# A change to a kernel

A Trainium2 kernel in raw Bass. Each change is traced through the code before it is run; then its result is given, and at the end why.

## The inputs

The reference program's inputs, by name, type and shape:

~~~text
x: float32 [128, 128, 128]
adj: float32 [128, 128]
L0_gnn_Wg0: float32 [128, 128]
L0_gnn_bg0: float32 [128]
L0_gnn_Wg1: float32 [128, 128]
L0_gnn_bg1: float32 [128]
L0_gnn_Wih: float32 [4, 512, 128]
L0_gnn_Whh: float32 [4, 512, 128]
L0_gnn_bih: float32 [4, 512]
L0_gnn_bhh: float32 [4, 512]
L1_gnn_W: float32 [128, 384]
L2_gnn_W1: float32 [256, 128]
L2_gnn_b1: float32 [256]
L2_gnn_g1: float32 [256]
L2_gnn_be1: float32 [256]
L2_gnn_W2: float32 [128, 256]
L2_gnn_b2: float32 [128]
L2_gnn_g2: float32 [128]
L2_gnn_be2: float32 [128]
L3_gnn_W: float32 [3, 128, 128]
L3_gnn_bias: float32 [128]
~~~

## The kernel

This version passes the check below. Parts that the changes do not touch are left out, as marked.

~~~python
from contextlib import ExitStack
import concourse.bass as bass
from concourse import mybir
ALU = mybir.AluOpType
ACT = mybir.ActivationFunctionType
AX = mybir.AxisListType
F32 = mybir.dt.float32
F32R = mybir.dt.float32r
BF16 = mybir.dt.bfloat16
P = 128
EPS = 1e-5
MASKED = -1e30
LANES = 3
LB = 8
LC = LB * P
HALF = LC // 2
GB = 4
# ... lines 18 to 24 stand in the diff
load_0 load_1 load_2 load_3 load_4 load_5 load_6 load_7 load_8 load_9 load_10 load_11 load_12 load_13 load_14
load_15
"""
PE_ORDER = """
gcn0_0 gcn0_1 gcn1_0 gcn1_1 gcn2_0 gcn2_1 gcn3_0 gcn3_1 lstm0_0 lstm1_0 lstm0_1 lstm1_1 gcn0_2 lstm2_0 gcn1_2
# ... lines 30 to 161 left out
def wait_if(eng, sem, value):
    if not (isinstance(value, int) and value <= 0):
        eng.wait_ge(sem, value)
def gnn_stack(nc, x_sbd, adj, adjT, Wg0, bg0, Wg1, bg1, WihT, WhhT, bih, bhh, Wqkv, W1T, b1, g1, be1,
              W2T, b2, g2, be2, W3, bias3, out_tbd):
    B = x_sbd.shape[1]
    UNITS = B // LB
    GROUPS = B // GB
    STEPS = lstm_steps()
# ... lines 171 to 179 left out
        for at, (what, n, unit) in enumerate(order):
            do(at, what, n, unit, unit % LANES, unit // LANES)
    def groups(eng, order, do, pairs=2):
        for head in range(2 * pairs):
            for what, part, late in order:
                if head >= late:
                    do(what, part, head - late, (head - late) % 2)
        with eng.Fori(pairs, GROUPS // 2) as i:
            for head in range(2):
                for what, part, late in order:
                    do(what, part, i * 2 + (head - late), (head - late) % 2)
        for head in range(GROUPS, GROUPS + max(late for _, _, late in order)):
            for what, part, late in order:
                if late > head - GROUPS:
                    do(what, part, head - late, (head - late) % 2)
# ... lines 195 to 208 left out
    with ctx:
        def sb(name, cols, dt=F32):
            return ctx.enter_context(nc.sbuf_tensor(name, [P, cols], dt))
        def sem(name):
            return ctx.enter_context(nc.semaphore(name))
        def lane_sems(name):
            return [sem(f"{name}_{s}") for s in range(LANES)]
        banks = ctx.enter_context(nc.psum_tensor("banks", [P, 8, 512], F32))
        xs_all = sb("x_all", B * P)
        consts = sb("consts", 1024)
        mask = sb("mask", GC, BF16)
        ident_bf = sb("ident_bf", P, BF16)
        class Area:
            def __init__(self, whole, at=0):
                self.whole, self.at = whole, at
            def take(self, cols):
                self.at += cols
                assert self.at <= self.whole.shape[1], (self.at, self.whole.shape)
                return self.whole[:, self.at - cols:self.at]
        def pair(pool, cols):
            return (pool.take(cols), pool.take(cols))
        def cut(hl, a, b):
            return (hl[0][:, a:b], hl[1][:, a:b])
        c = Area(consts)
        ident = c.take(P)
        out_bias = c.take(1)
        lstm_bias = c.take(SKIPS * 4)
        bias_parts = c.take(2 * SKIPS * 4)
        minus_half = c.take(2 * LB)
# ... lines 238 to 244 stand in the diff
        ones_sq = c.take(P)
        wqkv_r = pair(Area(sb("wqkv_rounded", 2 * 3 * P, F32R)), 3 * P)
        early = ExitStack()
        r = Area(early.enter_context(nc.sbuf_tensor("early_rounded", [P, LANES * 4 * LC + 2 * (7 * 4 + 3) * P + 4 * P],
                                                    F32R)))
        order = list(range(1, LANES)) + [0]
        mid_h = {lane: (pair(r, LC), pair(r, LC)) for lane in order}
# ... lines 252 to 273 left out
        w1_r = pair(kept_r, 2 * P)
        hatT_r = pair(kept_r, P)
        assert kept_r.whole.shape[1] + 14 * P <= (LANES - 1) * 4 * LC
        kept = Area(sb("kept_scratch", 14 * P + GROUPS * 18))
        raw2 = {"w1": kept.take(2 * P), "w2": kept.take(2 * P), "w3": kept.take(3 * P), "hatT": kept.take(P),
                "adjk": kept.take(3 * P)}
        nadj, nadjT, diag = kept.take(P), kept.take(P), kept.take(P)
        splits2 = [("w1", w1_r), ("hatT", hatT_r)]
        bn1_stats = kept.take(GROUPS * 2 * 6)
        bn2_stats = kept.take(GROUPS * 6)
# ... lines 284 to 298 stand in the diff
        mix_f = [f3.take(GB * 3 * P) for _ in range(2)]
        z_f, oT_f = f3.take(GC), f3.take(GC)
        y3 = [f3.take(GC) for _ in range(2)]
        y4 = [f3.take(GC) for _ in range(2)]
        x3_f = [f3.take(GC) for _ in range(4)]
        o_f = [f3.take(GC) for _ in range(2)]
        x2_back = [f3.take(GC) for _ in range(2)]
# ... lines 306 to 308 left out
        weights_in, lstm_weights_in, lstm_weights_lo = sem("weights_in"), sem("lstm_weights_in"), sem("lstm_weights_lo")
        late_weights_in = sem("late_weights_in")
        ident_zero, ident_one = sem("ident_zero"), sem("ident_one")
        weights_hi, weights_lo = sem("weights_hi"), sem("weights_lo")
        rowsum_product = sem("rowsum_product")
        rows_zero, rows_hi, rows_made, consts_made = sem("rows_zero"), sem("rows_hi"), sem("rows_made"), sem("consts_made")
        pow_ready = sem("pow_ready")
        ones_made = sem("ones_made")
# ... lines 317 to 331 left out
        def mm3(pe, out, wt, mv, start=True, stop=True):
            pe.matmul(out, wt[0], mv[0], start=start, stop=False)
            pe.matmul(out, wt[1], mv[0], start=False, stop=False)
            return pe.matmul(out, wt[0], mv[1], start=False, stop=stop)
        def each_batch(ap):
            return ap.unsqueeze(1).broadcast_to([P, LB // 2, P])
        def f32(ap):
            return ap.bitcast(F32)
        def by_batch(ap, n):
            return ap.rearrange("q (b t) -> q b t", b=n)
# ... lines 342 to 347 left out
        def turned(ap):
            return ap.rearrange("q (b t) -> q t b", b=LB // 2)
        def windows(ap, step):
            p, t, half, nw, _ = step
# ... lines 352 to 369 left out
        def ln_cols(s, nb):
            t = small[s]
            st = t[:, 0:6 * nb].rearrange("q (b k) -> q b k", k=6)
            rest = [t[:, 6 * LB + j * LB:6 * LB + j * LB + nb] for j in range(6)]
            return st, rest
        def ln_statistics(dve, y, s, nb, work, base, done, negate=False):
# ... lines 376 to 378 left out
            ins.then_inc(work, 1)
            dve.wait_ge(work, base + 1)
            nc.vector.tensor_tensor(d, st[:, :, 1], st[:, :, 4], ALU.subtract)
            nc.vector.scalar_tensor_tensor(out=m2, in0=st[:, :, 2], scalar=P * EPS, in1=st[:, :, 5],
                                           op0=ALU.add, op1=ALU.add).then_inc(work, 1)
            dve.wait_ge(work, base + 2)
            nc.vector.scalar_tensor_tensor(out=q, in0=d, scalar=0.25, in1=d, op0=ALU.mult, op1=ALU.mult)
            nc.vector.scalar_tensor_tensor(out=mean, in0=d, scalar=-0.5 if negate else 0.5, in1=st[:, :, 4],
                                           op0=ALU.mult, op1=ALU.subtract if negate else ALU.add).then_inc(work, 1)
            dve.wait_ge(work, base + 3)
            nc.vector.scalar_tensor_tensor(out=var, in0=m2, scalar=1.0 / P, in1=q,
                                           op0=ALU.mult, op1=ALU.add).then_inc(done, 1)
        def ln_moments(pool, s, nb, work, base, done):
            st, (d, m2, q, mean, var, half) = ln_cols(s, nb)
            pool.wait_ge(work, base + 1)
            nc.gpsimd.tensor_tensor(d, st[:, :, 1], st[:, :, 4], ALU.subtract)
            nc.gpsimd.tensor_tensor(m2, st[:, :, 2], st[:, :, 5], ALU.add).then_inc(work, 1)
            pool.wait_ge(work, base + 2)
            nc.gpsimd.tensor_tensor(half, d, minus_half[:, 0:nb], ALU.mult)
# ... lines 398 to 404 stand in the diff
            st, _ = ln_cols(s, nb)
            for b in range(nb):
                ins = nc.vector.bn_stats(st[:, b, :], y[:, b * P:(b + 1) * P])
            return ins
        def ln_rstd(s, nb):
            _, (_, _, _, _, var, rstd) = ln_cols(s, nb)
            return nc.gpsimd.tensor_tensor(rstd, var, minus_half[:, 0:nb], ALU.pow)
        def ln_apply(dst, y, s, nb):
            _, (_, _, _, mean, _, rstd) = ln_cols(s, nb)
            for b in range(nb):
                ins = nc.vector.tensor_scalar(dst[:, b * P:(b + 1) * P], y[:, b * P:(b + 1) * P],
                                              mean[:, b:b + 1], rstd[:, b:b + 1], ALU.subtract, ALU.mult)
            return ins
        def late_cols(u):
            t = late_small[:, u * 24 * GB:(u + 1) * 24 * GB]
# ... lines 420 to 435 stand in the diff
        late_hi, late_lo = sem("late_hi"), sem("late_lo")
        x2_hi, x2_lo, agg_sums, agg_kept, agg_hi, agg_lo = (sem("x2_hi"), sem("x2_lo"), sem("agg_sums"),
                                                            sem("agg_kept"), sem("agg_hi"), sem("agg_lo"))
        w1_sums, bn1_done = sem("w1_sums"), sem("bn1_done")
        bn_work_done, bn_var, bn_rstd = sem("bn_work_done"), sem("bn_var"), sem("bn_rstd")
        aggb_hi, aggb_lo, w1b_sums, hid_kept = sem("aggb_hi"), sem("aggb_lo"), sem("w1b_sums"), sem("hid_kept")
        w2_sums, z_kept, bn2_done = sem("w2_sums"), sem("z_kept"), sem("bn2_done")
        z_scaled, z_turned, y3_made, y4_made = sem("z_scaled"), sem("z_turned"), sem("y3_made"), sem("y4_made")
        late_work, late_var, late_rstd, shift4 = sem("late_work"), sem("late_var"), sem("late_rstd"), sem("shift4")
        x3_kept, mixed, mixes_kept = sem("x3_kept"), sem("mixed"), sem("mixes_kept")
        w3_sums, w3_kept, o_turned = sem("w3_sums"), sem("w3_kept"), sem("o_turned")
# ... lines 447 to 454 stand in the diff
            return xs_all[:, bass.ds(g * n, n)]
        def batches_of(unit):
            return slice(unit * LB, (unit + 1) * LB)
        block = ctx.enter_context(nc.Block())
        @block.sync
        def _(sp):
            def load(dst, src, sem=weights_in):
                sp.dma_start(dst, src).then_inc(sem, 16)
# ... lines 463 to 468 left out
            def do(at_event, what, n, unit, lane, rr):
# ... lines 470 to 476 left out
            for dst, src in ((raw2["w1"], W1T), (raw2["w2"], W2T), (raw2["w3"], W3), (nadj, adj), (nadjT, adjT)):
                sp.dma_start(dst, src).then_inc(late_weights_in, 16)
            sp.dma_start(out_bias, bias3.unsqueeze(1)).then_inc(late_weights_in, 16)
# ... lines 480 to 483 left out
            def rows(g):
# ... lines 485 to 512 left out
        def _(pool):
# ... lines 514 to 521 left out
            for n, (name, (hi, lo)) in enumerate(splits[:3]):
                pool.wait_ge(weights_hi, n + 1)
                nc.gpsimd.tensor_tensor(lo, raw[name], f32(hi), ALU.subtract).then_inc(weights_lo, 1)
            pool.wait_ge(pow_ready, 1)
            ORDER = order_of(POOL_ORDER)
            def do(at_event, what, n, unit, lane, rr):
# ... lines 528 to 531 left out
                if what == "cast":
                    src, dst, view = state_parts(n, lane)
                    pool.wait_ge(states[lane], rr * NSTEP + n + 1)
                    nc.gpsimd.tensor_copy(view(dst[0]), view(src)).then_inc(states_hi[lane], 1)
# ... lines 536 to 540 left out
            for k, (comp, sign) in enumerate(((ALU.is_equal, 1), (ALU.is_gt, 1), (ALU.is_gt, -1))):
                nc.gpsimd.affine_select(out=raw2["adjk"][:, k * P:(k + 1) * P], in_=nadjT, compare_op=comp, fill=0.0,
# ... lines 543 to 545 left out
            def do(what, part, g, place):
                if what == "copy":
                    wait_if(pool, x_turned, g)
                    nc.gpsimd.tensor_copy(xg, xcols(g)).then_inc(xg_copied, 1)
                    if isinstance(g, int) and g == 0:
                        prepare()
# ... lines 552 to 571 stand in the diff
            def split_late_weights():
# ... lines 573 to 579 stand in the diff
            pool.wait_ge(bn_var, 2)
            nc.gpsimd.tensor_tensor(bn_work[:, 8:9], bn_work[:, 6:7], minus_half[:, 0:1], ALU.pow)\
              .then_inc(bn_rstd, 1)
            def do(what, part, g, place):
                pool.wait_ge(late_var, g + 1)
                wait_if(pool, out_ready, g - 5)
                wait_if(pool, x3_kept, min(g - 1, GROUPS) if isinstance(g, int) else g - 1)
                _, _, _, mean, var, rstd = late_cols(place % 2)
                lo = GB if isinstance(g, int) and g >= GROUPS else 0
                hi = GB if isinstance(g, int) and g < 4 else 2 * GB
# ... lines 590 to 592 left out
                if hi == GB:
                    nc.gpsimd.memset(shift_cols[:, (place % 2) * GB:(place % 2) * GB + GB], 0.0).then_inc(shift4, 1)
                else:
                    nc.gpsimd.tensor_tensor(shift_cols[:, (place % 2) * GB:(place % 2) * GB + GB],
                                            mean[:, GB:2 * GB], rstd[:, GB:2 * GB], ALU.mult).then_inc(shift4, 1)
# ... lines 598 to 605 left out
        def _(act):
            def copy(dst, src):
                return nc.scalar.activation(dst, src, ACT.Copy)
# ... lines 609 to 625 left out
            def do(at_event, what, n, unit, lane, rr):
# ... lines 627 to 629 left out
                if what == "gcn":
                    for half in range(2):
                        cols = slice(half * HALF, (half + 1) * HALF)
# ... lines 633 to 642 left out
                if what == "gates":
                    step = STEPS[n]
                    cols = step_cols(step)
                    if n:
                        act.wait_ge(states[lane], rr * NSTEP + n)
                    for j, gate in enumerate(step[4]):
                        act.wait_ge(gate_sums[lane], rr * NGATE + gate_at[n] + j + 1)
                        at = (step[0] - 1) * 4 + gate
                        nc.scalar.activation(gate_f[lane][gate][:, 0:cols],
                                             bank(bank_set("lstm", n, unit), gate)[:, 0:cols],
                                             ACT.Tanh if gate == G else ACT.Sigmoid,
                                             bias=lstm_bias[:, at:at + 1]).then_inc(gates_open[lane], 1)
                if what == "tanh":
                    cols = step_cols(STEPS[n])
# ... lines 657 to 660 left out
            def do(what, part, g, place):
                if what == "turned":
                    act.wait_ge(x_turned, g + 1)
                    wait_if(act, v_sums, g)
                    copy(xT_r[0], banks[:, 4, :]).then_inc(xT_hi, 1)
                    if isinstance(g, int) and g == 1:
                        act.wait_ge(adjk_made, 3)
                        act.wait_ge(hat_turned, 1)
                        for name, (hi, _) in splits2:
# ... lines 670 to 706 stand in the diff
                for m in range(2):
                    act.wait_ge(w1b_sums, g * 2 + m + 1)
                    wait_if(act, w2_sums, g - 1)
                    nc.scalar.activation(hid_f[u][m], banks[:, 2 * u + m, :], ACT.Relu, bias=bn_work[:, 14 + m:15 + m],
                                         scale=bn_work[:, 10 + m:11 + m]).then_inc(hid_kept, 1)
            def second_sums(i, u):
                g = i * 2 + u
                act.wait_ge(w2_sums, g + 1)
                copy(xcols(g), banks[:, 4 + u, :]).then_inc(z_kept, 1)
# ... lines 716 to 728 left out
            def do(what, part, g, place):
                if what == "scaled":
                    wait_if(act, z_turned, g)
                    nc.scalar.activation(z_f, xcols(g), ACT.Identity, bias=bn_work[:, 14:15],
                                         scale=bn_work[:, 10:11]).then_inc(z_scaled, 1)
# ... lines 734 to 742 left out
                if what == "norm":
                    act.wait_ge(shift4, g + 5)
                    wait_if(act, out_stored[place % 2], (g - place % 2) * 8)
                    _, _, _, _, _, rstd = late_cols(place % 2)
                    for b in range(GB):
                        at = (place % 2) * GB + b
                        ins = nc.scalar.activation(o_f[place % 2][:, b * P:(b + 1) * P],
                                                   y4[place % 2][:, b * P:(b + 1) * P], ACT.Identity,
                                                   bias=shift_cols[:, at:at + 1], scale=rstd[:, GB + b:GB + b + 1])
                    ins.then_inc(out_ready, 1)
            late_groups(act, [("norm", 0, 6), ("sums", 0, 4), ("scaled", 0, 0), ("mixed", 0, 3), ("mixed", 1, 3), ("mixed", 2, 3),
                              ("mixed", 3, 3)], do)
        @block.vector
        def _(dve):
# ... lines 757 to 776 left out
            def do(at_event, what, n, unit, lane, rr):
                if what == "gcn":
                    for half in range(2):
                        cols = slice(half * HALF, (half + 1) * HALF)
# ... lines 781 to 795 left out
                if what == "cell":
                    step = STEPS[n]
                    p, t, _, _, gates = step
                    cols = step_cols(step)
# ... lines 800 to 812 left out
                if what == "hidden":
# ... lines 814 to 820 left out
                    nc.vector.tensor_tensor(view(src), like_windows(gate_f[lane][O], step),
                                            like_windows(gate_f[lane][G], step), ALU.mult).then_inc(states[lane], 1)
                if what == "low":
                    src, dst, view = state_parts(n, lane)
# ... lines 825 to 827 left out
                if what == "residual":
                    for half in range(2):
                        cols = slice(half * HALF, (half + 1) * HALF)
                        dve.wait_ge(h_turned[lane], rr * 2 + half + 1)
                        nc.vector.tensor_tensor(h_f[lane][:, cols], x_in[lane][:, cols],
                                                bank(bank_set(what, n, unit), half), ALU.add)\
# ... lines 834 to 836 left out
                    ln_statistics(dve, h_f[lane], lane, LB, norm_work[lane], rr * 5 + 2, variances[lane])
                if what == "norm":
                    dve.wait_ge(rstds[lane], rr + 1)
                    ln_apply(xcols(unit, LC), h_f[lane], lane, LB).then_inc(x1_kept[lane], 1)
# ... lines 841 to 848 stand in the diff
            nc.vector.tensor_tensor(nadjT, nadjT, ident, ALU.add).then_inc(hat_work_done, 1)
            dve.wait_ge(hat_work_done, 1)
            nc.vector.tensor_reduce(out=hat_work[:, 0:1], in_=nadj, axis=AX.X, op=ALU.add)
            nc.vector.tensor_reduce(out=hat_work[:, 1:2], in_=nadjT, axis=AX.X, op=ALU.add)
            nc.vector.tensor_tensor(diag, nadj, ident, ALU.mult).then_inc(hat_work_done, 1)
            dve.wait_ge(hat_work_done, 2)
            nc.vector.tensor_reduce(out=hat_work[:, 2:3], in_=diag, axis=AX.X, op=ALU.add)
            nc.vector.tensor_tensor(hat_work[:, 3:4], hat_work[:, 0:1], hat_work[:, 1:2], ALU.add)\
              .then_inc(hat_work_done, 1)
            dve.wait_ge(hat_work_done, 3)
            nc.vector.tensor_tensor(hat_work[:, 4:5], hat_work[:, 3:4], hat_work[:, 2:3], ALU.subtract)\
              .then_inc(hat_work_done, 1)
            def do(what, part, g, place):
# ... lines 862 to 936 stand in the diff
                ins = nc.vector.bn_aggr(bn_work[:, 2 * m:2 * m + 2], bn1_v[:, m, :, :].rearrange("q g k -> q (g k)"))
            ins.then_inc(bn_work_done, 1)
            dve.wait_ge(bn_work_done, 1)
            mv = bn_work[:, 0:4].rearrange("q (m k) -> q m k", k=2)
            nc.vector.tensor_tensor(bn_work[:, 4:6], mv[:, :, 0], bn_cols[:, 0:2], ALU.add).then_inc(bn_work_done, 1)
            nc.vector.tensor_scalar(bn_work[:, 6:8], mv[:, :, 1], EPS, None, ALU.add).then_inc(bn_var, 1)
            dve.wait_ge(bn_work_done, 2)
            nc.vector.tensor_tensor(bn_work[:, 12:14], bn_cols[:, 0:2], bn_work[:, 4:6], ALU.subtract)\
# ... lines 945 to 954 left out
            def agg_parts(i, u):
                g = i * 2 + u
                wait_if(dve, w1b_sums, (g - 2) * 2 + 2)
                nc.vector.tensor_copy(agg_r[u][0], xcols(g)).then_inc(aggb_hi, 1)
                dve.wait_ge(aggb_hi, g + 1)
                nc.vector.tensor_tensor(agg_r[u][1], xcols(g), f32(agg_r[u][0]), ALU.subtract).then_inc(aggb_lo, 1)
            def second_stats(i, u):
# ... lines 962 to 964 left out
                dst = bn2_stats[:, at:at + 6] if isinstance(at, int) else bn2_stats[:, bass.ds(at, 6)]
# ... lines 966 to 996 left out
            def statistics(k, third, fourth, place):
                st, d, m2, mean, var, _ = late_cols(place % 2)
                lo, hi = (0 if third else GB), (2 * GB if fourth else GB)
                d, m2, mean, var = (col[:, lo:hi] for col in (d, m2, mean, var))
                st = st[:, lo:hi, :]
# ... lines 1002 to 1016 left out
            def add_third(g, place):
                st = late_cols(place % 2)[0]
# ... lines 1019 to 1028 left out
            def add_fourth(g, place):
                st = late_cols(place % 2)[0]
# ... lines 1031 to 1037 left out
            def norm_third(g, place):
                _, _, _, mean, _, rstd = late_cols(place % 2)
# ... lines 1040 to 1066 left out
        def _(pe):
# ... lines 1068 to 1086 left out
            def do(at_event, what, n, unit, lane, rr):
# ... lines 1088 to 1136 left out
                if what == "residual":
                    banks_free(at_event)
                    pe.wait_ge(states[lane], rr * NSTEP + NSTEP)
                    for half in range(2):
                        for b in range(LB // 2):
                            state = batch_major(h_f[lane], half)[:, b, :]
                            ins = pe.transpose(bank(banks_of, half)[:, b * P:(b + 1) * P], state, ident)
                        ins.then_inc(h_turned[lane], 1)
# ... lines 1145 to 1245 stand in the diff
                pe.wait_ge(aggb_lo, g + 1)
                for m in range(2):
                    wait_if(pe, hid_kept, (g - 2) * 2 + m + 1)
                    mm3(pe, banks[:, 2 * u + m, :], cut(w1_r, m * P, (m + 1) * P), agg_r[u]).then_inc(w1b_sums, 1)
# ... lines 1250 to 1271 left out
            pe.wait_ge(bn2_done, GROUPS)
            pe.wait_ge(z_kept, GROUPS)
            def do(what, part, g, place):
# ... lines 1275 to 1337 left out
~~~

## The check

Each version is built for the chip and then run in the instruction-level simulator with its race detector on. The run must end, and the outputs must be finite and agree with the reference within bounds. A version can fail by a data race, a semaphore race, a deadlock, NaN or inf, wrong values, a read of memory that it has not written, or a refusal by the build. The simulator fills memory that was never written with NaN and refuses most reads of bytes that still belong to an earlier tile.

## Change 1, to the kernel above

~~~diff
--- before.py
+++ after.py
@@ -18,7 +18,6 @@
 GC = GB * P
 HEADS = 4
 DH = P // HEADS
-VW = 2 * DH
 SKIPS = 4
 I, F, G, O = range(4)
 SP_ORDER = """
@@ -238,7 +237,6 @@
         bn_cols = c.take(16)
         bn_work = c.take(32)
         small = [c.take(6 * LB + 6 * LB) for _ in range(LANES)]
-        rden = c.take(GB * HEADS)
         maxes = c.take(GB * HEADS)
         shift_cols = c.take(2 * GB)
         hat_work = c.take(8)
@@ -284,15 +282,16 @@
         x2_r = pair(kept_r, GC)
         agg_r = [pair(kept_r, GC) for _ in range(2)]
         mid = ExitStack()
-        rm = Area(mid.enter_context(nc.sbuf_tensor("attention_rounded", [P, 20 * GC], F32R)))
-        xT_r, q_r = pair(rm, GC), pair(rm, GC)
-        kd_r = [pair(rm, HEADS * GC) for _ in range(2)]
-        fm = Area(mid.enter_context(nc.sbuf_tensor("attention_scratch", [P, 18 * GC], F32)))
+        rm = Area(mid.enter_context(nc.sbuf_tensor("attention_rounded", [P, 2 * GC], F32R)))
+        xT_r = pair(rm, GC)
+        fm = Area(mid.enter_context(nc.sbuf_tensor("attention_scratch", [P, 17 * GC], F32)))
         xg = fm.take(GC)
-        prob = [fm.take(HEADS * P) for _ in range(GB)]
+        q_f, k_f = fm.take(GC), fm.take(GC)
+        prob = [fm.take(2 * HEADS * P) for _ in range(2)]
         probT = [fm.take(HEADS * P) for _ in range(GB)]
-        vals = [fm.take(GB * HEADS * VW) for _ in range(2)]
-        attT = [fm.take(GC) for _ in range(2)]
+        vals = [fm.take(GB * HEADS * DH) for _ in range(2)]
+        attT = fm.take(GC)
+        dens = [fm.take(2 * P) for _ in range(2)]
         y_f, x2_f = fm.take(GC), fm.take(GC)
         mid.close()
         f3 = Area(sb("late_scratch", 21 * GC))
@@ -398,7 +397,7 @@
             nc.gpsimd.tensor_scalar(m2, m2, 1.0 / P, EPS, ALU.mult, ALU.add).then_inc(work, 1)
             pool.wait_ge(work, base + 3)
             nc.gpsimd.tensor_tensor(q, half, half, ALU.mult)
-            nc.gpsimd.tensor_tensor(mean, st[:, :, 4], half, ALU.subtract).then_inc(work, 1)
+            nc.gpsimd.tensor_tensor(mean, half, st[:, :, 4], ALU.subtract).then_inc(work, 1)
             pool.wait_ge(work, base + 4)
             nc.gpsimd.tensor_tensor(var, m2, q, ALU.add).then_inc(done, 1)
         def ln_sums(y, s, nb):
@@ -420,16 +419,15 @@
             st = t[:, 0:12 * GB].rearrange("q (b k) -> q b k", k=6)
             return [st] + [t[:, (12 + 2 * j) * GB:(14 + 2 * j) * GB] for j in range(5)]
         xg_copied, x_turned, xT_hi, xT_lo = sem("xg_copied"), sem("x_turned"), sem("xT_hi"), sem("xT_lo")
-        k_sums, k_hi, k_lo, q_sums, q_hi, q_lo = (sem("k_sums"), sem("k_hi"), sem("k_lo"), sem("q_sums"),
-                                                  sem("q_hi"), sem("q_lo"))
-        v_sums, v_kept, v_ones, k_zeros, k0_zeros = (sem("v_sums"), sem("v_kept"), sem("v_ones"), sem("k_zeros"),
-                                                    sem("k0_zeros"))
+        k_sums, k_kept, q_sums, q_kept = sem("k_sums"), sem("k_kept"), sem("q_sums"), sem("q_kept")
+        v_sums, v_kept = sem("v_sums"), sem("v_kept")
         scores, row_max, shifted, exps = sem("scores"), sem("row_max"), sem("shifted"), sem("exps")
         prob_turned, probT_kept, attended = sem("prob_turned"), sem("probT_kept"), sem("attended")
         y_sums = sem("y_sums")
-        att_kept, att_turned = sem("att_kept"), sem("att_turned")
+        inverted, divided, att_turned = sem("inverted"), sem("divided"), sem("att_turned")
         att_work, var2, rstd2, x2_kept = sem("att_work"), sem("var2"), sem("rstd2"), sem("x2_kept")
-        ATT_WORK = 6
+        shift2 = sem("shift2")
+        ATT_WORK = 4
         hat_work_done, hat_pow, hat_product, hat_turned = (sem("hat_work_done"), sem("hat_pow"),
                                                            sem("hat_product"), sem("hat_turned"))
         adjk_made = sem("adjk_made")
@@ -447,8 +445,8 @@
         x2_stored, x2_loaded = sem("x2_stored"), [sem(f"x2_loaded_{u}") for u in range(2)]
         out_ready, out_stored = sem("out_ready"), [sem(f"out_stored_{u}") for u in range(2)]
         NCONV, NLSTM = 5, 6
-        def key_block(ap, h):
-            return ap.rearrange("q (b h j) -> q b h j", b=GB, h=HEADS)[h * DH:(h + 1) * DH, :, h, :]
+        def heads_of(ap):
+            return ap.rearrange("q (h b j) -> q h b j", h=HEADS, b=GB // 2)
         def xcols(g, n=GC):
             if isinstance(g, int):
                 return xs_all[:, g * n:(g + 1) * n]
@@ -552,20 +550,16 @@
                     if isinstance(g, int) and g == 1:
                         split_late_weights()
                 if what == "rstd":
-                    ln_moments(pool, 0, GB, att_work, g * ATT_WORK + 2, var2)
+                    ln_moments(pool, 0, GB, att_work, g * ATT_WORK, var2)
                     pool.wait_ge(var2, g + 1)
                     ln_rstd(0, GB).then_inc(rstd2, 1)
-                if what == "add":
-                    pool.wait_ge(att_work, g * ATT_WORK + 2)
-                    nc.gpsimd.tensor_tensor(y_f, y_f, xcols(g), ALU.add).then_inc(y_sums, 1)
+                    pool.wait_ge(rstd2, g + 1)
+                    _, (_, _, _, mean, _, rstd) = ln_cols(0, GB)
+                    nc.gpsimd.tensor_tensor(shift_cols[:, 0:GB], mean, rstd, ALU.mult).then_inc(shift2, 1)
                 if what == "x2_low":
                     pool.wait_ge(x2_hi, g + 1)
                     nc.gpsimd.tensor_tensor(x2_r[1], x2_f, f32(x2_r[0]), ALU.subtract).then_inc(x2_lo, 1)
             def prepare():
-                for part in kd_r[1]:
-                    nc.gpsimd.memset(f32(part), 0.0).then_inc(k_zeros, 1)
-                for v in vals:
-                    nc.gpsimd.memset(v, 1.0).then_inc(v_ones, 1)
                 pool.wait_ge(hat_work_done, 4)
                 nc.gpsimd.tensor_tensor(hat_work[:, 5:6], hat_work[:, 4:5], minus_half[:, 0:1], ALU.pow)\
                   .then_inc(hat_pow, 1)
@@ -573,7 +567,7 @@
                 for n, (name, (hi, lo)) in enumerate(splits2):
                     pool.wait_ge(late_hi, n + 1)
                     nc.gpsimd.tensor_tensor(lo, raw2[name], f32(hi), ALU.subtract).then_inc(late_lo, 1)
-            groups(pool, [("add", 0, 3), ("rstd", 0, 3), ("copy", 0, 0), ("x2_low", 0, 3)], do, pairs=3)
+            groups(pool, [("copy", 0, 0), ("rstd", 0, 3), ("x2_low", 0, 3)], do, pairs=3)
             pool.wait_ge(bn_var, 1)
             nc.gpsimd.tensor_tensor(bn_work[:, 8:10], bn_work[:, 6:8], minus_half[:, 0:2], ALU.pow)\
               .then_inc(bn_rstd, 1)
@@ -670,37 +664,44 @@
                             copy(hi, raw2[name]).then_inc(late_hi, 1)
                 if what == "keys":
                     act.wait_ge(k_sums, g + 1)
-                    if isinstance(g, int) and g < 2:
-                        act.wait_ge(k_zeros if g else k0_zeros, 2)
-                    wait_if(act, scores, (g - 1) * GB)
-                    for h in range(HEADS):
-                        copy(key_block(kd_r[place][0], h), by_batch(banks[h * DH:(h + 1) * DH, 4, :], GB))\
-                            .then_inc(k_hi, 1)
+                    wait_if(act, scores, g)
+                    copy(k_f, banks[:, 4, :]).then_inc(k_kept, 1)
                 if what == "queries":
                     act.wait_ge(q_sums, g + 1)
-                    wait_if(act, scores, g * GB)
-                    nc.scalar.activation(q_r[0], banks[:, 5, :], ACT.Copy, scale=DH ** -0.5).then_inc(q_hi, 1)
+                    wait_if(act, scores, g)
+                    nc.scalar.activation(q_f, banks[:, 5, :], ACT.Copy, scale=DH ** -0.5).then_inc(q_kept, 1)
+                if what == "values":
+                    act.wait_ge(v_sums, g + 1)
+                    wait_if(act, attended, (g - 1) * GB)
+                    copy(vals[place], banks[:, 6, :]).then_inc(v_kept, 1)
                 if what == "exp":
-                    act.wait_ge(shifted, g * GB + part + 1)
+                    act.wait_ge(shifted, g * 2 + part + 1)
                     nc.scalar.activation(prob[part], prob[part], ACT.Exp).then_inc(exps, 1)
                 if what == "probT":
                     act.wait_ge(prob_turned, g * GB + part + 1)
                     wait_if(act, attended, (g - 1) * GB + part + 1)
-                    copy(probT[part], banks[:, 2 + part % 2, :]).then_inc(probT_kept, 1)
-                if what == "attended":
-                    act.wait_ge(attended, g * GB + GB)
-                    for j in range(2):
-                        copy(attT[j], banks[:, 6 + j, :]).then_inc(att_kept, 1)
+                    copy(probT[part], banks[:, 6, :]).then_inc(probT_kept, 1)
+                if what == "norm":
+                    act.wait_ge(shift2, g + 1)
+                    wait_if(act, x2_lo, g)
+                    wait_if(act, x2_stored, g * 16)
+                    _, (_, _, _, _, _, rstd) = ln_cols(0, GB)
+                    for b in range(GB):
+                        ins = nc.scalar.activation(x2_f[:, b * P:(b + 1) * P], y_f[:, b * P:(b + 1) * P], ACT.Identity,
+                                                   bias=shift_cols[:, b:b + 1], scale=rstd[:, b:b + 1])
+                    ins.then_inc(x2_kept, 1)
                 if what == "round":
                     act.wait_ge(x2_kept, g + 1)
                     wait_if(act, agg_sums, g)
                     copy(x2_r[0], x2_f).then_inc(x2_hi, 1)
                 if what == "aggregated":
                     act.wait_ge(agg_sums, g + 1)
-                    wait_if(act, w1_sums, g * 2)
-                    copy(agg_r[0][0], banks[:, 4, :]).then_inc(agg_hi, 1)
+                    wait_if(act, w1_sums, (g - 1) * 2)
+                    copy(agg_r[place][0], banks[:, 4, :]).then_inc(agg_hi, 1)
                     copy(xcols(g), banks[:, 4, :]).then_inc(agg_kept, 1)
-            groups(act, [("turned", 0, 2), ("exp", 2, 3), ("probT", 0, 3), ("keys", 0, 2), ("probT", 1, 3), ("probT", 2, 3), ("exp", 3, 3), ("queries", 0, 2), ("probT", 3, 3), ("round", 0, 4), ("attended", 0, 3), ("exp", 0, 2), ("exp", 1, 2), ("aggregated", 0, 4)], do, pairs=3)
+            groups(act, [("keys", 0, 1), ("queries", 0, 1), ("exp", 0, 2), ("values", 0, 1), ("turned", 0, 0), ("probT", 0, 2),
+                         ("probT", 1, 2), ("exp", 1, 2), ("probT", 2, 2), ("aggregated", 0, 4), ("probT", 3, 2),
+                         ("norm", 0, 3), ("round", 0, 3)], do, pairs=3)
             act.wait_ge(bn_work_done, 6)
             def hidden(i, u):
                 g = i * 2 + u
@@ -841,8 +842,6 @@
             cycles(ORDER, do)
             for lane in range(LANES):
                 dve.wait_ge(x1_kept[lane], units_of(lane))
-            for part in kd_r[0]:
-                nc.vector.memset(f32(part), 0.0).then_inc(k0_zeros, 1)
             dve.wait_ge(late_weights_in, 16 * LATE)
             dve.wait_ge(adjk_made, 3)
             nc.vector.tensor_tensor(nadj, nadj, ident, ALU.add)
@@ -862,75 +861,47 @@
                 if what == "turned":
                     dve.wait_ge(xT_hi, g + 1)
                     nc.vector.tensor_tensor(xT_r[1], banks[:, 4, :], f32(xT_r[0]), ALU.subtract).then_inc(xT_lo, 1)
-                if what == "keys":
-                    dve.wait_ge(k_hi, g * HEADS + HEADS)
-                    for h in range(HEADS):
-                        hi, lo = (key_block(kd_r[place][j], h) for j in range(2))
-                        ins = nc.vector.tensor_tensor(lo, by_batch(banks[h * DH:(h + 1) * DH, 4, :], GB), f32(hi),
-                                                      ALU.subtract)
-                    ins.then_inc(k_lo, 1)
-                if what == "queries":
-                    dve.wait_ge(q_hi, g + 1)
-                    nc.vector.scalar_tensor_tensor(out=q_r[1], in0=banks[:, 5, :], scalar=DH ** -0.5, in1=f32(q_r[0]),
-                                                   op0=ALU.mult, op1=ALU.subtract).then_inc(q_lo, 1)
-                    if isinstance(g, int) and g == 0:
-                        finish_hat()
-                if what == "values":
-                    dve.wait_ge(v_sums, g + 1)
-                    if isinstance(g, int) and g == 0:
-                        dve.wait_ge(v_ones, 2)
-                    wait_if(dve, attended, (g - 1) * GB)
-                    nc.vector.tensor_copy(vals[place].rearrange("q (n d) -> q n d", d=VW)[:, :, 0:DH],
-                                          banks[:, 5, :].rearrange("q (n d) -> q n d", d=DH)).then_inc(v_kept, 1)
                 if what == "soft":
-                    dve.wait_ge(scores, g * GB + part + 1)
-                    score = banks[:, part % 2, :].rearrange("q (h j) -> q h j", h=HEADS)
-                    largest = maxes[:, part * HEADS:(part + 1) * HEADS]
+                    dve.wait_ge(scores, g + 1)
+                    score = banks[:, 0:HEADS, part * 2 * P:(part + 1) * 2 * P].rearrange("q h (b j) -> q h b j", b=GB // 2)
+                    n = GB // 2 * HEADS
+                    largest = maxes[:, part * n:(part + 1) * n].rearrange("q (h b) -> q h b", h=HEADS)
                     nc.vector.tensor_reduce(out=largest, in_=score, axis=AX.X, op=ALU.max).then_inc(row_max, 1)
-                    dve.wait_ge(row_max, g * GB + part + 1)
-                    wait_if(dve, prob_turned, (g - 1) * GB + part + 1)
-                    nc.vector.tensor_tensor(prob[part].rearrange("q (h j) -> q h j", h=HEADS), score,
-                                            largest.unsqueeze(2).broadcast_to([P, HEADS, P]),
+                    dve.wait_ge(row_max, g * 2 + part + 1)
+                    wait_if(dve, prob_turned, (g - 1) * GB + 2 * part + 2)
+                    nc.vector.tensor_tensor(heads_of(prob[part]), score,
+                                            largest.unsqueeze(3).broadcast_to([P, HEADS, GB // 2, P]),
                                             ALU.subtract).then_inc(shifted, 1)
                 if what == "divide":
+                    dve.wait_ge(attended, g * GB + 2 * part + 2)
+                    wait_if(dve, att_turned, g)
+                    nc.vector.reciprocal(dens[part], banks[:, 7, 2 * P:4 * P]).then_inc(inverted, 1)
+                    dve.wait_ge(inverted, g * 2 + part + 1)
+                    nc.vector.tensor_tensor(attT[:, part * 2 * P:(part + 1) * 2 * P], banks[:, 7, 0:2 * P],
+                                            dens[part], ALU.mult).then_inc(divided, 1)
+                if what == "add":
                     dve.wait_ge(att_turned, g + 1)
-                    n = GB * HEADS // 2
-                    outs = [banks[:, 6 + j, :].rearrange("q (b h d) -> q b h d", b=GB, h=2) for j in range(2)]
-                    dens = [rden[:, j * n:(j + 1) * n].rearrange("q (b h) -> q b h", h=2) for j in range(2)]
-                    for j in range(2):
-                        ins = nc.vector.reciprocal(dens[j].unsqueeze(3), outs[j][:, :, :, DH:DH + 1])
-                    ins.then_inc(att_work, 1)
-                    dve.wait_ge(att_work, g * ATT_WORK + 1)
-                    for j in range(2):
-                        dst = y_f.rearrange("q (b k h d) -> q b k h d", b=GB, k=2, h=2)[:, :, j, :, :]
-                        ins = nc.vector.tensor_tensor(dst, outs[j][:, :, :, 0:DH],
-                                                      dens[j].unsqueeze(3).broadcast_to([P, GB, 2, DH]), ALU.mult)
-                    ins.then_inc(att_work, 1)
-                if what == "add":
+                    wait_if(dve, x2_kept, g)
+                    nc.vector.tensor_tensor(y_f, banks[:, 7, :], xcols(g), ALU.add).then_inc(y_sums, 1)
                     dve.wait_ge(y_sums, g + 1)
                     ln_sums(y_f, 0, GB).then_inc(att_work, 1)
-                if what == "norm":
-                    dve.wait_ge(rstd2, g + 1)
-                    wait_if(dve, x2_lo, g)
-                    wait_if(dve, x2_stored, g * 16)
-                    ln_apply(x2_f, y_f, 0, GB).then_inc(x2_kept, 1)
                 if what == "agg_low":
                     dve.wait_ge(agg_kept, g + 1)
-                    nc.vector.tensor_tensor(agg_r[0][1], banks[:, 4, :], f32(agg_r[0][0]), ALU.subtract)\
+                    nc.vector.tensor_tensor(agg_r[place][1], banks[:, 4, :], f32(agg_r[place][0]), ALU.subtract)\
                       .then_inc(agg_lo, 1)
                 if what == "stats":
                     dve.wait_ge(w1_sums, g * 2 + part + 1)
                     at = part * GROUPS * 6 + g * 6
                     dst = bn1_stats[:, at:at + 6] if isinstance(at, int) else bn1_stats[:, bass.ds(at, 6)]
                     nc.vector.bn_stats(dst, banks[:, 5, :]).then_inc(bn1_done, 1)
-            def finish_hat():
-                dve.wait_ge(hat_pow, 1)
-                nc.vector.tensor_scalar(diag, ident, hat_work[:, 5:6], None, ALU.mult).then_inc(hat_work_done, 1)
-                nc.vector.tensor_scalar(nadjT, nadjT, hat_work[:, 5:6], None, ALU.mult).then_inc(hat_work_done, 1)
-                dve.wait_ge(hat_work_done, 6)
-                dve.wait_ge(hat_product, 1)
-                nc.vector.tensor_tensor(raw2["hatT"], nadjT, banks[:, 0, 0:P], ALU.mult).then_inc(hat_turned, 1)
-            groups(dve, [("queries", 0, 1), ("norm", 0, 3), ("soft", 0, 1), ("soft", 1, 1), ("stats", 1, 4), ("soft", 2, 1), ("agg_low", 0, 3), ("divide", 0, 2), ("values", 0, 1), ("turned", 0, 0), ("soft", 3, 1), ("add", 0, 2), ("stats", 0, 3), ("keys", 0, 0)], do, pairs=3)
+            dve.wait_ge(hat_pow, 1)
+            nc.vector.tensor_scalar(diag, ident, hat_work[:, 5:6], None, ALU.mult).then_inc(hat_work_done, 1)
+            nc.vector.tensor_scalar(nadjT, nadjT, hat_work[:, 5:6], None, ALU.mult).then_inc(hat_work_done, 1)
+            dve.wait_ge(hat_work_done, 6)
+            dve.wait_ge(hat_product, 1)
+            nc.vector.tensor_tensor(raw2["hatT"], nadjT, banks[:, 0, 0:P], ALU.mult).then_inc(hat_turned, 1)
+            groups(dve, [("divide", 1, 3), ("soft", 0, 2), ("add", 0, 3), ("soft", 1, 2), ("stats", 0, 5), ("turned", 0, 0),
+                         ("divide", 0, 2), ("agg_low", 0, 4), ("stats", 1, 5)], do, pairs=3)
             bn1_v = bn1_stats.rearrange("q (m g k) -> q m g k", m=2, k=6)
             dve.wait_ge(bn1_done, 2 * GROUPS)
             for m in range(2):
@@ -1145,101 +1116,98 @@
             cycles(ORDER, do)
             for lane in range(LANES):
                 pe.wait_ge(x1_kept[lane], units_of(lane))
-            ATTENTION = [("score", 1, 1), ("first", 1, 4), ("score", 2, 1), ("aggregate", 0, 3), ("attended", 0, 2), ("values", 0, 1), ("turn", 0, 0), ("probT", 0, 1), ("score", 3, 1), ("keys", 0, 0), ("first", 0, 3), ("attend", 0, 1), ("probT", 1, 1), ("probT", 2, 1), ("queries", 0, 0), ("attend", 1, 1), ("probT", 3, 1), ("attend", 2, 1), ("attend", 3, 1), ("score", 0, 0)]
-            BANK = {"turn": 4, "keys": 4, "aggregate": 4, "queries": 5, "values": 5, "first": 5}
-            LEFT = {"turn": xT_lo, "keys": k_lo, "aggregate": agg_lo, "queries": q_lo, "values": v_kept,
-                    "first": bn1_done}
-            def bank_free(what, part, g):
-                at = [v[0:2] for v in ATTENTION].index((what, part))
-                behind = ATTENTION[at][2]
-                for _ in range(8 * len(ATTENTION)):
-                    at -= 1
-                    if at < 0:
-                        at, behind = at + len(ATTENTION), behind - 1
-                    user, half, late = ATTENTION[at]
-                    if BANK.get(user) != BANK[what]:
-                        continue
-                    before = g + (behind - late)
-                    if isinstance(before, int) and not 0 <= before < GROUPS:
-                        continue
-                    pe.wait_ge(LEFT[user], before * 2 + (half + 1) if user == "first" else before + 1)
-                    return
+            pe.wait_ge(hat_work_done, 5)
+            pe.wait_ge(ones_made, 1)
+            pe.matmul(banks[:, 0, 0:P], ones_sq, diag, start=True, stop=True).then_inc(hat_product, 1)
+            def upto(g):
+                return min(g, GROUPS) if isinstance(g, int) else g
             def do(what, part, g, place):
                 if what == "turn":
                     pe.wait_ge(xg_copied, g + 1)
-                    bank_free(what, part, g)
+                    wait_if(pe, k_kept, g)
                     for b in range(GB):
                         ins = pe.transpose(banks[:, 4, b * P:(b + 1) * P], xg[:, b * P:(b + 1) * P], ident)
                     ins.then_inc(x_turned, 1)
                 if what == "keys":
                     pe.wait_ge(xT_lo, g + 1)
-                    bank_free(what, part, g)
+                    wait_if(pe, agg_lo, g - 3)
                     mm3(pe, banks[:, 4, :], cut(wqkv_r, P, 2 * P), xT_r).then_inc(k_sums, 1)
                 if what == "queries":
-                    pe.wait_ge(xT_lo, g + 1)
-                    bank_free(what, part, g)
+                    wait_if(pe, bn1_done, (g - 4) * 2)
                     mm3(pe, banks[:, 5, :], cut(wqkv_r, 0, P), xT_r).then_inc(q_sums, 1)
-                    if isinstance(g, int) and g == 0:
-                        pe.wait_ge(hat_work_done, 5)
-                        pe.wait_ge(ones_made, 1)
-                        pe.matmul(banks[:, 0, 0:P], ones_sq, diag, start=True, stop=True).then_inc(hat_product, 1)
                 if what == "values":
-                    bank_free(what, part, g)
+                    wait_if(pe, probT_kept, (g - 1) * GB)
                     for b in range(GB):
-                        ins = mm3(pe, banks[:, 5, b * P:(b + 1) * P], cut(xT_r, b * P, (b + 1) * P),
+                        ins = mm3(pe, banks[:, 6, b * P:(b + 1) * P], cut(xT_r, b * P, (b + 1) * P),
                                   cut(wqkv_r, 2 * P, 3 * P))
                     ins.then_inc(v_sums, 1)
-                if what == "score":
+                if what == "scores":
+                    if isinstance(g, int) and g == 0:
+                        pe.wait_ge(hat_turned, 1)
+                    wait_if(pe, shifted, g * 2)
+                    for h in range(HEADS):
+                        pe.matmul(banks[:, h, :], ident_bf[:, :], mask[:, :], start=True, stop=False)
+                    pe.wait_ge(k_kept, g + 1)
+                    pe.wait_ge(q_kept, g + 1)
+                    for b in range(GB):
+                        for h in range(HEADS):
+                            rows, cols = slice(h * DH, (h + 1) * DH), slice(b * P, (b + 1) * P)
+                            ins = pe.matmul(banks[:, h, cols], q_f[rows, cols], k_f[rows, cols], start=False,
+                                            stop=b == GB - 1)
+                    ins.then_inc(scores, 1)
+                if what == "probT":
+                    pe.wait_ge(exps, g * 2 + part // 2 + 1)
                     if part == 0:
-                        if isinstance(g, int) and g == 0:
-                            pe.wait_ge(hat_turned, 1)
-                        pe.wait_ge(k_lo, g + 1)
-                        pe.wait_ge(q_lo, g + 1)
-                    wait_if(pe, shifted, g * GB + part - 1)
-                    out = banks[:, part % 2, :]
-                    keys = kd_r[place]
-                    at = part * HEADS * P
-                    pe.matmul(out, ident_bf[:, :], mask[:, :], start=True, stop=False)
-                    mm3(pe, out, cut(q_r, part * P, (part + 1) * P), cut(keys, at, at + HEADS * P), start=False)\
-                        .then_inc(scores, 1)
-                if what == "probT":
-                    pe.wait_ge(exps, g * GB + part + 1)
-                    wait_if(pe, probT_kept, g * GB + part - 1)
+                        pe.wait_ge(v_kept, upto(g + 2))
+                        wait_if(pe, probT_kept, g * GB)
+                    else:
+                        pe.wait_ge(probT_kept, g * GB + part)
                     for h in range(HEADS):
-                        ins = pe.transpose(banks[:, 2 + part % 2, h * P:(h + 1) * P],
-                                           prob[part][:, h * P:(h + 1) * P], ident)
+                        ins = pe.transpose(banks[:, 6, h * P:(h + 1) * P], heads_of(prob[part // 2])[:, h, part % 2, :],
+                                           ident)
                     ins.then_inc(prob_turned, 1)
                 if what == "attend":
                     if part == 0:
-                        pe.wait_ge(v_kept, g + 1)
-                        wait_if(pe, att_work, (g - 1) * ATT_WORK + 2)
+                        wait_if(pe, y_sums, g)
+                    if part == 2:
+                        pe.wait_ge(divided, g * 2 + 1)
                     pe.wait_ge(probT_kept, g * GB + part + 1)
+                    at = (part % 2) * P
                     for h in range(HEADS):
-                        at, rows = (part * HEADS + h) * VW, (h % 2) * VW
-                        ins = pe.matmul(banks[rows:rows + VW, 6 + h // 2, part * P:(part + 1) * P],
-                                        vals[place][:, at:at + VW], probT[part][:, h * P:(h + 1) * P],
-                                        start=True, stop=True)
+                        rows, of = slice(h * DH, (h + 1) * DH), (part * HEADS + h) * DH
+                        pe.matmul(banks[rows, 7, at:at + P], vals[place][:, of:of + DH],
+                                  probT[part][:, h * P:(h + 1) * P], start=True, stop=True)
+                    for h in range(HEADS):
+                        rows = slice(h * DH, (h + 1) * DH)
+                        ins = pe.matmul(banks[rows, 7, 2 * P + at:3 * P + at], ones_sq[:, 0:DH],
+                                        probT[part][:, h * P:(h + 1) * P], start=True, stop=True)
                     ins.then_inc(attended, 1)
-                if what == "attended":
-                    pe.wait_ge(att_kept, g * 2 + 2)
-                    for j in range(2):
-                        for b in range(GB):
-                            ins = pe.transpose(banks[:, 6 + j, b * P:(b + 1) * P], attT[j][:, b * P:(b + 1) * P],
-                                               ident)
+                if what == "back":
+                    pe.wait_ge(divided, g * 2 + 2)
+                    for b in range(GB):
+                        ins = pe.transpose(banks[:, 7, b * P:(b + 1) * P], attT[:, b * P:(b + 1) * P], ident)
                     ins.then_inc(att_turned, 1)
                 if what == "aggregate":
                     if isinstance(g, int) and g == 0:
                         pe.wait_ge(late_lo, len(splits2))
                     pe.wait_ge(x2_lo, g + 1)
-                    bank_free(what, part, g)
+                    pe.wait_ge(xT_lo, upto(g + 5))
+                    wait_if(pe, agg_lo, g)
                     for b in range(GB):
                         ins = mm3(pe, banks[:, 4, b * P:(b + 1) * P], cut(x2_r, b * P, (b + 1) * P), hatT_r)
                     ins.then_inc(agg_sums, 1)
                 if what == "first":
-                    pe.wait_ge(agg_lo, g + 1)
-                    bank_free(what, part, g)
-                    mm3(pe, banks[:, 5, :], cut(w1_r, part * P, (part + 1) * P), agg_r[0]).then_inc(w1_sums, 1)
-            groups(pe, ATTENTION, do, pairs=3)
+                    if part == 0:
+                        pe.wait_ge(agg_lo, g + 1)
+                        pe.wait_ge(q_kept, upto(g + 5))
+                        wait_if(pe, bn1_done, g * 2)
+                    else:
+                        pe.wait_ge(bn1_done, g * 2 + 1)
+                    mm3(pe, banks[:, 5, :], cut(w1_r, part * P, (part + 1) * P), agg_r[place]).then_inc(w1_sums, 1)
+            groups(pe, [("scores", 0, 2), ("back", 0, 3), ("keys", 0, 1), ("queries", 0, 1), ("values", 0, 1),
+                        ("turn", 0, 0), ("probT", 0, 2), ("first", 0, 5), ("probT", 1, 2), ("aggregate", 0, 4),
+                        ("attend", 0, 2), ("attend", 1, 2), ("probT", 2, 2), ("first", 1, 5), ("probT", 3, 2),
+                        ("attend", 2, 2), ("attend", 3, 2)], do, pairs=3)
             pe.wait_ge(bn1_done, 2 * GROUPS)
             def first_again(i, u):
                 g = i * 2 + u
~~~

### Trace

1. Hunks in order.
 - `VW` and `rden` go.
 - `attention_rounded` shrinks to 2*GC and `attention_scratch` to 17*GC. New tiles are `q_f`, `k_f`, two double-size `prob`, one `attT` and `dens`.
 - `ln_moments` negates `mean`.
 - Semaphores are regrouped, with `ATT_WORK = 4` and a new `shift2`. `heads_of` replaces `key_block`.
 - Pool loses the add and the memsets and gains the shift product.
 - ACT gains `values` and `norm`.
 - DVE gains a halved `soft`, `divide` and `add`; the hat work moves in front of its loop.
 - PE drops `bank_free` for written waits. Scores use banks 0-3, transposes and values bank 6, attention bank 7.

2. Space. Scratch holds xg 1, q/k 2, prob 4, probT 4, vals 2, attT 1, dens 1, y/x2 2, in all 17 GC as declared. Rounded is one pair, 2 GC. What is taken from `consts` shrinks; the tensor keeps its 1024 columns. Mid falls from 38 to 19 GC, and `late_scratch` stays at 21 GC, below the old peak.

3. Does a late tile now cover a mid tile still in use? With both starting at one base, `x2_f` sits at GC slot 18. The printed takes put `x2_back[0]` at slot 18 too (6+2+2+2+4+2). The old occupant of that slot was in `kd_r[1]`. `x2_back` is filled by SP, whose waits (lines 485 to 512) are left out. It reloads rows that were stored under `x2_stored`, so a wait on stores must exist for the DRAM bytes; whether it covers the last store is not printed. It stays a residual risk. For compute writers of the late area, `bn1_done` of 2*GROUPS lies behind all of `first`, hence behind every `x2_lo`.

4. Mid over early. PE waits on all `x1_kept` before its first transpose, so the ACT and DVE mid writes follow. The first write of xg by Pool is behind left-out lines. The old Pool memset of `kd_r[1]` came from `prepare`, which contained no such wait, so any wait it needed stood earlier.

5. Hat start. DVE reaches `hat_work_done` 4, then waits for `hat_pow`. Pool does copy(0) with no wait, then `prepare`. DVE makes 5 and 6; PE waits for 5 and posts `hat_product`; DVE posts `hat_turned`. No circle. Bank 0 is then guarded by `pe.wait_ge(hat_turned, 1)` in scores(0).

6. Bank 4 at head H: keys(H-1), turn(H), aggregate(H-4).
 - keys waits `xT_lo` H and `agg_lo` H-4, which is aggregate(H-5).
 - turn waits `k_kept` H.
 - aggregate waits `xT_lo` H+1.

 At head GROUPS there is no turn. keys(GROUPS-1) is followed by aggregate(GROUPS-4), whose `upto` wait is only `xT_lo` GROUPS. Is the ACT copy of the keys still reading? In between, probT0(GROUPS-2) waits `v_kept` >= GROUPS, and ACT's list has `values` after `keys`. The Trainium skill's PSUM page calls the ScalarE queue strict FIFO, and `values(GROUPS-1)` is a later read on it. Since `first` also waits on `q_kept` GROUPS, again after keys, the copy is complete.

7. Bank 5. queries(H-1) waits `bn1_done` 2(H-5), all of first(H-6). first0(H-5) waits `q_kept` H; first1 waits `bn1_done` 2g+1. Bank 6: values(H-1) waits `probT_kept` 4(H-2). probT0 waits `v_kept` H, and each later part waits for its predecessor's copy. At head GROUPS+1 `upto` caps at GROUPS, and no values run there.

8. Bank 7. attend0(g) waits `y_sums` g, add(g-1) having read it. attend2 waits `divided` 2g+1, after divide0 has read both halves. back(g) waits 2g+2, and add waits `att_turned`. Column tiles at rows 0/32/64/96 use start=True with no accumulation, so cleared bits in a quadrant hurt nobody. `dens` is rewritten only after `att_turned` >= g, which implies `divided` 2g.

9. Banks 0-3. The mask matmul with start=True sets all 512 columns of bank h; four batches add at 128 columns each with start=False, stop at b=3. Row tile h always writes bank h, so two different 32-row tiles never share a bank, as the skill's PSUM page demands. scores(g) waits `shifted` 2g, both halves. Operand starts 0..96 are legal tile positions. Each product is q^T k over 32 rows of one head, the value the block-diagonal keys gave.

10. Softmax shapes. `score` is [P,4,2,128] and `largest` [P,4,2] from 8 columns of 16. One PSUM input each, three free dims. The prob layout (h b j) matches `heads_of(prob[part // 2])[:, h, part % 2, :]`. soft(part) waits `prob_turned` 4(g-1)+2part+2. Values offset b*128+h*32 equals the column layout of bank 6. Ones of 32 columns replicate the denominator on each head's rows, so the product in `divide` aligns; the denominator is at least 1. `ones_sq` was already used as a full ones matrix after `ones_made`.

11. Layer norm. `att_work` per group: DVE 1, Pool d/m2 2, scaled m2 3, mean 4; base g*4 agrees. half = -0.5d, so half - st4 = -(st1+st4)/2; times rstd it is the right bias for Identity. The printed lane norms use `ln_statistics`, so the sign change has no printed second user. Pool waits `rstd2` before the product. `rstd` and `shift_cols` are rewritten only after add(g), which waits `x2_kept` g, meaning norm(g-1) is done. The same wait protects `y_f`.

12. Buffers.
 - `k_f`/`q_f` wait `scores` g.
 - `xT_r` waits `v_sums` g.
 - `vals[place]` waits `attended` 4(g-1), meaning groups through g-2.
 - `agg_r[place]` waits `w1_sums` 2(g-1), meaning first(g-2).
 - `x2_f` waits `x2_lo` g and the store.
 - `x2_r` waits `agg_sums` g.

 Parities match for odd lateness: 2i-5 is odd and (0-5)%2 is 1.

13. Deadlock, middle head H.
 - DVE divide1(H-3) uses attends of the last head; PE scores uses its keys, queries and soft. back follows divide1, add follows back, soft1 follows.
 - PE keys, queries, values, turn; ACT keys, queries, exp0, values, turned.
 - PE probT0, then first0; DVE stats0, turned; PE aggregate gets `xT_lo` H+1, then attend0/1. ACT copies probT1 before exp1.
 - DVE divide0; PE probT2, first1, probT3, attend2/3.
 - ACT aggregated, probT3, norm after Pool's shift, round after `agg_sums`; Pool x2_low.

 Nothing waits on a later item. Head 0 has only copy, turn and turned. At head 1, ACT's turned(1) needs `hat_turned`, already coming. Tail heads only drop users.

14. Weighing. No printed line yields a certain fault. The riskiest new access is aggregate(GROUPS-4) over keys in bank 4, closed by the `v_kept` wait of probT0 and by `q_kept` in `first`. What remains is the unseen SP wait over the new place of `x2_f`, which would be a race. The forecast is a pass.

Verdict before the run: it passes the check (chance of passing: 80 in 100).

### Result

The version passed the check. It also gave the right result on a Trainium2 chip.

## Why change 1 passed

A near version failed with a data race:

~~~text
PsumBankConflict: PSUM bank conflict (core 0): PE WRITE(banks) and the earlier DVE READ(banks) both use PSUM bank 5, partitions 0-31, and nothing orders them: the earlier instruction is DVE instruction #1764 and engine PE is only synchronized with DVE instructions through #1763.
Prior Instruction I-6440 : DVE BNStats wait:S[w1_sums]>=60 out=[dt.float32@kept_scratch_set+2158:[[2368, 128], [1, 6]]] in=[dt.float32@banks_set+2560:[[4096, 128], [1, 512]]]  update:S[bn1_done]++1
[cut]
~~~

From that version to this one:

~~~diff
--- before.py
+++ after.py
@@ -1160,4 +1160,5 @@
                     if part == 0:
                         pe.wait_ge(v_kept, upto(g + 2))
+                        wait_if(pe, probT_kept, g * GB)
                     else:
                         pe.wait_ge(probT_kept, g * GB + part)
@@ -1192,4 +1193,5 @@
                     pe.wait_ge(x2_lo, g + 1)
                     pe.wait_ge(xT_lo, upto(g + 5))
+                    wait_if(pe, agg_lo, g)
                     for b in range(GB):
                         ins = mm3(pe, banks[:, 4, b * P:(b + 1) * P], cut(x2_r, b * P, (b + 1) * P), hatT_r)
@@ -1199,4 +1201,5 @@
                         pe.wait_ge(agg_lo, g + 1)
                         pe.wait_ge(q_kept, upto(g + 5))
+                        wait_if(pe, bn1_done, g * 2)
                     else:
                         pe.wait_ge(bn1_done, g * 2 + 1)
~~~

The weak place is the drain, where the users of bank 5 thin out. The message's offset fits GROUPS = 32: 1792 + 192 + 29·6 = 2158. Its reader waits for `w1_sums` ≥ 60, so it is `stats` part 1 of group 29.

The last `queries` runs at head 32, and its `bn1_done` wait goes with it. Heads 33 and 34 are still ordered through `back`: it waits for `divided`, and DVE makes that in `divide` part 1, after the previous head's `stats` part 1. At head 35 there is no `back`. Without the line, `first` part 0 of group 30 has only `agg_lo` ≥ 31 and the old `q_kept`. DVE runs `("agg_low", 0, 4)` just before `("stats", 1, 5)`, so `agg_lo` 31 precedes the group-29 read. That fits "only synchronized with DVE instructions through #1763" against reader #1764. The PE writer is unnamed and is likely this `first`.

`wait_if(pe, bn1_done, g * 2)` demands 60 for group 30, exactly that read's increment. The deciding rule is that another engine's PSUM read must be complete before PE writes the same bank and quadrant. The PSUM page and the message both give it. The near version on a chip: not run.

The trace in hindsight. The deciding place was not closed. Step 7 treats bank 5 with `queries` present, citing "first0(H-5) waits `q_kept` H", and never asks what orders `first` part 0 after the preceding `stats` part 1 once `queries` and `back` have ended. The `bn1_done` wait there goes unmentioned. Step 13's "Tail heads only drop users" is used for deadlock alone; the waits dropped with them were not followed. Step 14 ranks bank 4 at the end of the keys as riskiest instead. Steps 3 and 4 rest on left-out lines. The pass shows no race reported over the new place of `x2_f`; the unseen SP wait itself remains unread.

To carry over. When a software-pipelined loop's PSUM bank guards are rewritten by hand, walk every drain head after each user of the bank ends, and check that the next writer is still ordered behind the last reader, for example by a wait that covers its own increment or that of a later compute instruction on its engine, and not only behind an earlier instruction on that engine.
